# A change to a kernel

A Trainium2 kernel in Tile for eight cores. Each change is traced through the code before it is run; then its result is given, and at the end why.

## The inputs

From the reference program:

~~~python
kernel_name = 'mk_recurrent_d1_jaxref_r8_1aa4d4'
_drawn_inputs = setup_float32
def setup_float32(seed: int=0):
    np.random.seed(seed)
    _w = jnp.asarray
    def _L0_attn_setup():
        import jax, jax.numpy as jnp
        import numpy as np
        DIM = 128
        DIM_HEADS = 128
        HEADS = 8
        DHEAD = DIM_HEADS // HEADS
        EPS = 1e-06
        def _l2norm(t, axis=-1):
            n = jnp.sqrt(jnp.sum(t * t, axis=axis, keepdims=True))
            return t / jnp.maximum(n, 1e-12)
        key = jax.random.key(0)
        k1, k2, k3 = jax.random.split(key, 3)
        x = jax.random.normal(k1, (8, 512, DIM), dtype=jnp.float32)
        norm_weight = jnp.ones((DIM,), dtype=jnp.float32)
        w_qkv = jax.random.normal(k2, (3 * DIM_HEADS, DIM), dtype=jnp.float32) * (1.0 / np.sqrt(DIM))
        temperature = jnp.zeros((HEADS, 1, 1), dtype=jnp.float32)
        w_out = jax.random.normal(k3, (DIM, DIM_HEADS), dtype=jnp.float32) * (1.0 / np.sqrt(DIM_HEADS))
        return {'x': x, 'norm_weight': norm_weight, 'w_qkv': w_qkv, 'temperature': temperature, 'w_out': w_out}
    _L0_attn_in = _L0_attn_setup()
    def _L0_ffn_setup():
        import jax, jax.numpy as jnp
        import numpy as np
        B, S, D, E, F = (2, 256, 128, 8, 512)
        key = jax.random.key(0)
        ks = jax.random.split(key, 4)
        return {'hidden_states': jax.random.normal(ks[0], (B, S, D), dtype=jnp.float32), 'Wr': jax.random.normal(ks[1], (D, E), dtype=jnp.float32) * (1.0 / np.sqrt(D)), 'W1': jax.random.normal(ks[2], (E, D, F), dtype=jnp.float32) * (1.0 / np.sqrt(D)), 'b1': jnp.zeros((E, F), dtype=jnp.float32), 'W2': jax.random.normal(ks[3], (E, F, D), dtype=jnp.float32) * (1.0 / np.sqrt(F)), 'b2': jnp.zeros((E, D), dtype=jnp.float32)}
    _L0_ffn_in = _L0_ffn_setup()
    _d = {'L0_attn_x': _L0_attn_in['x'], 'L0_attn_norm_weight': _L0_attn_in['norm_weight'], 'L0_attn_w_qkv': _L0_attn_in['w_qkv'], 'L0_attn_temperature': _L0_attn_in['temperature'], 'L0_attn_w_out': _L0_attn_in['w_out'], 'L0_ffn_Wr': _L0_ffn_in['Wr'], 'L0_ffn_W1': _L0_ffn_in['W1'], 'L0_ffn_b1': _L0_ffn_in['b1'], 'L0_ffn_W2': _L0_ffn_in['W2'], 'L0_ffn_b2': _L0_ffn_in['b2']}
    _x0 = _d['L0_attn_x']
    _d['L0_attn_x'] = jax.random.normal(jax.random.fold_in(jax.random.key(0), 1), (2, 1024, 128), dtype=_x0.dtype)
    del _x0
    return _d
def setup_float32(seed=0):
    import zlib
    import numpy as np
    out = dict(_drawn_inputs(seed))
    spreads = {'L0_attn_norm_weight': (1.0, 0.6),
     'L0_attn_temperature': (0.0, 2.0),
     'L0_ffn_b1': (0.0, 0.8),
     'L0_ffn_b2': (0.0, 0.8)}
    factors = {}
    for name, (base, spread) in spreads.items():
        noise = np.random.default_rng([zlib.crc32(name.encode()), seed]).standard_normal(out[name].shape)
        drawn = base * np.exp(spread * noise) if base else spread * noise
        out[name] = jnp.asarray(drawn.astype(out[name].dtype))
    for name, factor in factors.items():
        out[name] = (out[name] * factor).astype(out[name].dtype)
    return out
def setup_inputs():
    return {k: jnp.asarray(v).astype(jnp.bfloat16) for k, v in setup_float32(0).items()}
~~~

## The kernel

This version passes the check below.

~~~python
from contextlib import ExitStack
from concourse import bass, mybir
from concourse.libnrt import get_dma_mask_from_physical, logical_to_physical_core_id, PhysicalAddress
F32 = mybir.dt.float32
F16 = mybir.dt.float16
BF = mybir.dt.bfloat16
I32 = mybir.dt.int32
ACT = mybir.ActivationFunctionType
ALU = mybir.AluOpType
AX = mybir.AxisListType
ENG = mybir.EngineType
NE, FF, D, C = 8, 512, 128, 64
NS = NE * C
def input_shard_spec():
    return {"L0_attn_x": ("core_a", ("core_b", "hbm"), None)}
def kernel(tc, ins, outs):
    nc = tc.nc
    x, out = ins["L0_attn_x"], outs[0]
    wr, w1, w2 = ins["L0_ffn_Wr"], ins["L0_ffn_W1"], ins["L0_ffn_W2"]
    b1, b2 = ins["L0_ffn_b1"], ins["L0_ffn_b2"]
    wqkv, wout = ins["L0_attn_w_qkv"], ins["L0_attn_w_out"]
    nw, temp = ins["L0_attn_norm_weight"], ins["L0_attn_temperature"]
    V, S, G, T = nc.vector, nc.scalar, nc.gpsimd, nc.tensor
    with (
        tc.sbuf_pool(name="wk", bufs=1) as wk,
        tc.psum_pool(name="ps", bufs=8) as psp,
        tc.manual_schedule(engines={ENG.PE, ENG.Activation, ENG.DVE, ENG.Pool, ENG.SP}),
    ):
        def mm(o, l, r, **k):
            k.setdefault("start", True)
            k.setdefault("stop", True)
            T.matmul(o, lhsT=l, rhs=r, **k)
        def psum(shape, dt, name):
            return psp.tile(shape, dt, name=name, tag="ps")
        def sb(shape, dt, name):
            return wk.tile(shape, dt, name=name)
        x_sb = sb([128, 2, D], BF, "x_sb")
        wr_sb = sb([128, NE], BF, "wr_sb")
        wq_sb = sb([128, 3, D], BF, "wq_sb")
        wo_sb = sb([64, 2, D], BF, "wo_sb")
        b1w = sb([16, FF], BF, "b1w")
        b2r = sb([NE, D], BF, "b2r")
        nw_sb = sb([128, 1], BF, "nw_sb")
        tp_sb = sb([128, 1], BF, "tp_sb")
        w1_sb = [sb([128, 2, FF], BF, f"w1_{k}") for k in range(4)]
        w2_sb = [sb([128, 2, 4, D], BF, f"w2_{k}") for k in range(4)]
        nc.sync.dma_start(out=x_sb[:], in_=x.rearrange("o (p j) d -> p (o j) d", j=2))
        nc.sync.dma_start(out=wr_sb[:], in_=wr[:, :])
        nc.sync.dma_start(out=wq_sb[:], in_=wqkv.rearrange("(p t) c -> p t c", t=3))
        b1v = b1[:, :]
        for k in range(4):
            nc.sync.dma_start(out=w1_sb[k][:], in_=w1[2 * k:2 * k + 2].rearrange("e d f -> d e f"))
            if k == 0:
                nc.sync.dma_start(out=b1w[:, 0:FF - 1], in_=bass.AP(tensor=b1v.tensor, offset=b1v.offset,
                                                                   ap=[[1, 2], [FF, NE], [1, FF - 1]]))
            if k == 1:
                tv = temp[:, :, 0]
                nc.sync.dma_start(out=tp_sb[:], in_=bass.AP(tensor=tv.tensor, offset=tv.offset, ap=[[1, 8], [0, 16], [1, 1]]))
        nc.sync.dma_start(out=wo_sb[:], in_=wout.rearrange("(p t) c -> p t c", t=2))
        nc.sync.dma_start(out=b2r[:], in_=b2[:, :])
        for k in range(2):
            nc.sync.dma_start(out=w2_sb[k][:], in_=w2[2 * k:2 * k + 2].rearrange("e (p c) d -> p e c d", c=4))
        NP = 34
        gall = sb([128, 8, NP], F32, "gall")
        every = sb([128, 8, 2 * D], BF, "every")
        ident = sb([128, 128], BF, "ident")
        ones = sb([128, 128], BF, "ones")
        nones = sb([128, 128], BF, "nones")
        cm = sb([128, 128], BF, "cm")
        tri = sb([128, 128], BF, "tri")
        eps = sb([128, 2], F32, "eps")
        ee = sb([128, 1], F32, "ee")
        ev = sb([128, 2], F32, "ev")
        ncap = sb([1, 1], F32, "ncap")
        G.dma_start(out=nw_sb[:], in_=nw.rearrange("(p o) -> p o", o=1))
        V.memset(ident[:], 1.0)
        V.memset(eps[:, 0:1], 1e-5)
        V.memset(eps[:, 1:2], 1e-11)
        V.memset(tri[:], -1.0)
        V.memset(cm[:], 1.0 / 128.0)
        V.memset(ones[:], 1.0)
        V.memset(nones[:], -1.0)
        V.memset(ee[:], 2.718281828459045)
        V.memset(ev[:], -0.5)
        V.memset(ncap[:], -float(C))
        V.memset(every[:, 1:8, :], 0.0)
        pid = V.partition_id()
        bsel = V.snap(pid - pid % 4).with_bounds(min_val=0, max_val=4)
        warm = sb([1, 2], F32, "warm")
        S.activation(warm[:, 0:1], eps[0:1, 0:1], ACT.Sqrt)
        G.affine_select(out=ident[:], in_=ident[:], compare_op=ALU.is_equal, fill=0.0, base=0,
                        pattern=[[-1, 128]], channel_multiplier=1)
        base = sb([1, 2, NE], BF, "base")
        G.iota(base[:], pattern=[[0, 2], [-256, NE]], base=2048, channel_multiplier=0, allow_small_or_imprecise_dtypes=True)
        G.affine_select(out=tri[:], in_=tri[:], compare_op=ALU.is_ge, fill=0.0, base=-1,
                        pattern=[[1, 128]], channel_multiplier=-1)
        ion = sb([128, NE, C], F16, "ion")
        G.iota(ion[:], pattern=[[-256, NE], [-1, C]], base=2048, channel_multiplier=0, allow_small_or_imprecise_dtypes=True)
        eb = sb([16, 2, 2, 4, C], BF, "eb")
        def fill_eb(fn, h):
            for q in range(2):
                i0 = 8 * q + 4 * h
                fn(eb[:, h, q], ident[0:16, i0:i0 + 4].rearrange("a (b o) -> a b o", o=1).broadcast_to([16, 4, C]))
        fill_eb(S.copy, 0)
        bl8 = sb([128, 8], BF, "bl8")
        G.memset(bl8[:], 1.0)
        G.affine_select(out=bl8[:], in_=bl8[:], compare_op=ALU.is_ge, fill=0.0, base=0,
                        pattern=[[-16, 8]], channel_multiplier=1)
        G.affine_select(out=bl8[:], in_=bl8[:], compare_op=ALU.is_ge, fill=0.0, base=15,
                        pattern=[[16, 8]], channel_multiplier=-1)
        first_exchange = ExitStack()
        cc = first_exchange.enter_context(tc.collective(replica_groups=[list(range(8))], shared_outs=[gall[:]], sems=1))
        nwf = sb([128, 1], F32, "nwf")
        G.tensor_copy(nwf[:], nw_sb[:])
        fill_eb(G.tensor_copy, 1)
        st = sb([128, 2, 6], F32, "st")
        mv = sb([128, 2, 2], F32, "mv")
        mean, var = mv[:, :, 0], mv[:, :, 1]
        pp = psum([128, 2, NE], F32, "p_p")
        pxT = psum([128, 256], BF, "p_xT")
        pw = psum([128, NE], F32, "p_w")
        for j in range(2):
            T.transpose(pxT[:, j * 128:(j + 1) * 128], x_sb[:, j, :], ident[:])
            V.bn_stats(st[:, j, :], x_sb[:, j, :])
        mm(pw[:], cm[:], wr_sb[:])
        mm(pp[:], ones[0:1, :], base[:], stop=False)
        xT = sb([128, 256], BF, "xT")
        S.copy(xT[:], pxT[:])
        wrc = sb([128, 2, NE], BF, "wrc")
        wrf = sb([128, NE], F32, "wrf")
        xc = sb([128, 2, D], BF, "xc")
        V.bn_aggr(mv[:, 0, :], st[:, 0, :])
        V.tensor_tensor(wrc[:, 0, :], wr_sb[:], pw[:], ALU.subtract)
        V.bn_aggr(mv[:, 1, :], st[:, 1, :])
        V.tensor_tensor(wrf[:], wr_sb[:], pw[:], ALU.subtract)
        V.tensor_scalar(xc[:, 0, :], x_sb[:, 0, :], mv[:, 0, 0:1], None, ALU.subtract)
        V.tensor_tensor(wrc[:, 1, :], wrf[:], wrc[:, 0, :], ALU.subtract)
        V.tensor_scalar(xc[:, 1, :], x_sb[:, 1, :], mv[:, 1, 0:1], None, ALU.subtract)
        pwT = psum([128, 3, D], BF, "p_wT")
        for t in range(3):
            T.transpose(pwT[:, t, :], wq_sb[:, t, :], ident[:])
        pl = psum([128, 2, NE], F32, "p_l")
        for j in range(2):
            for i in range(2):
                mm(pl[:, j, :], xT[:, j * 128:(j + 1) * 128], wrc[:, i, :], start=i == 0, stop=i == 1)
        pxc = psum([128, 256], BF, "p_xcT")
        for j in range(2):
            T.transpose(pxc[:, j * 128:(j + 1) * 128], xc[:, j, :], ident[:])
        sd = sb([128, 2, 2], F32, "sd")
        S.activation(sd[:, 0, :], var, ACT.Sqrt, bias=eps[:, 0:1])
        S.activation(sd[:, 1, :], var, ACT.Sqrt, bias=eps[:, 1:2], scale=1.0 + 1e-6)
        wT = sb([128, 3 * D], BF, "wT")
        wTv = wT[:].rearrange("c (p t) -> c t p", t=3)
        S.mul(wTv[:, :, 0:86], pwT[:, :, 0:86], nwf[:])
        xcT = sb([128, 256], BF, "xcT")
        S.copy(xcT[:], pxc[:])
        lc = sb([128, 2, NE], F32, "lc")
        S.copy(lc[:], pl[:])
        mx = sb([128, 2, 1], F32, "mx")
        V.reduce_max(mx[:, :, 0], pl[:], axis=AX.X)
        rs = sb([128, 2, 2], F32, "rs")
        V.reciprocal(rs[:], sd[:])
        mask = sb([128, 2, NE], BF, "mask")
        V.tensor_tensor(mask[:], pl[:], mx[:].broadcast_to([128, 2, NE]), ALU.is_equal)
        mm(pp[:], tri[:], mask[:], start=False, stop=False)
        mm(pp[:, 1, :], nones[:], mask[:, 0, :], start=False)
        pct = psum([1, NE], F32, "p_ct")
        for j in range(2):
            mm(pct[:], ones[:, 0:1], mask[:, j, :], start=j == 0, stop=j == 1)
        xn = sb([128, 2, D], BF, "xn")
        for j in range(2):
            V.tensor_scalar(xn[:, j, :], xc[:, j, :], rs[:, 0, j:j + 1], None, ALU.mult)
        over = sb([1, NE], F32, "over")
        flag = sb([1, 1], F32, "flag")
        S.activation(over[:], pct[:], ACT.Relu, bias=ncap[:], accum_out=flag[:])
        cd = sb([128, 2, NE], F32, "cd")
        code = sb([128, 2], F32, "code")
        for j in range(2):
            V.tensor_tensor_reduce(out=cd[:, j, :], in0=pp[:, j, :], in1=mask[:, j, :], scale=1.0, scalar=0.0,
                                   op0=ALU.mult, op1=ALU.max, accum_out=code[:, j:j + 1])
        def bank(ph, h, cp):
            mm(ph[:], b1w[:, 2 * cp:FF - 1:4], eb[:, h], stop=False)
        phs = {}
        pqk = [psum([128, 2 * D], F32, f"p_qk{j}") for j in range(2)]
        qk = sb([128, 2, 2, D], BF, "qk")
        for j in range(2):
            mm(pqk[j][:], xcT[:, j * 128:(j + 1) * 128], wT[:, 0:2 * D])
            S.mul(qk[:, j].rearrange("p t c -> p (t c)"), pqk[j][:], rs[:, 1, j:j + 1])
        phs[0, 0] = psum([128, 2, 256], F32, "ph00")
        bank(phs[0, 0], 0, 0)
        S.mul(wTv[:, :, 86:128], pwT[:, :, 86:128], nwf[:])
        S.activation(warm[:, 1:2], eps[0:1, 0:1], ACT.Gelu)
        oh = sb([128, 2, NS], BF, "oh")
        ionf = ion[:].rearrange("p e c -> p (e c)")
        def one_hot(h, j):
            s = slice(h * 256, h * 256 + 256)
            V.tensor_scalar(oh[:, j, s], ionf[:, s], code[:, j:j + 1], None, ALU.is_equal)
        sq = sb([128, 2, 2, D], BF, "sq")
        one_hot(0, 0)
        one_hot(0, 1)
        one_hot(1, 0)
        for j in range(2):
            V.tensor_mul(sq[:, j], qk[:, j], qk[:, j])
        one_hot(1, 1)
        own = sb([128, 2, 1], F32, "own")
        far = sb([128, 2, 16], F32, "far")
        onb = sb([128, 2, 16], F32, "onb")
        G.tensor_tensor(own[:, :, 0], bl8[:, 0:2], bl8[:, 2:4], ALU.add)
        G.tensor_tensor(own[:, :, 0], own[:, :, 0], bl8[:, 4:6], ALU.add)
        G.tensor_tensor(own[:, :, 0], own[:, :, 0], bl8[:, 6:8], ALU.add)
        G.tensor_scalar(far[:], own[:].broadcast_to([128, 2, 16]), 1e14, -1e14, ALU.mult, ALU.add)
        G.tensor_scalar(onb[:], own[:].broadcast_to([128, 2, 16]), -1e30, 1e30, ALU.mult, ALU.add)
        G.tensor_scalar(onb[:], onb[:], 1.0, None, ALU.max)
        ly = sb([128, 2, NE], F32, "ly")
        for j in range(2):
            G.tensor_scalar(ly[:, j, :], lc[:, j, :], mx[:, j, :], rs[:, 0, j:j + 1], ALU.subtract, ALU.mult)
        tpf = sb([128, 1], F32, "tpf")
        G.tensor_copy(tpf[:], tp_sb[:])
        et = sb([128, 1], F32, "et")
        G.tensor_tensor(et[:], ee[:], tpf[:], ALU.pow)
        def gather(ps, o_, h):
            for j in range(2):
                mm(ps[:], xn[:, j, :], o_[:, j, h * 256:(h + 1) * 256], start=j == 0, stop=j == 1)
        psel = [psum([128, 256], F32, f"p_sel{h}") for h in range(2)]
        gather(psel[0], oh, 0)
        pS = psum([128, 32], F32, "p_s")
        pN = psum([128, 2], F32, "p_n")
        for j in range(2):
            for g in range(4):
                s = slice(32 * g, 32 * g + 32)
                mm(pS[s, :], qk[:, j, 0, s], qk[:, j, 1, s], start=j == 0, stop=j == 1)
        for t in range(2):
            for j in range(2):
                mm(pN[:, t:t + 1], sq[:, j, t, :], ones[:, 0:1], start=j == 0, stop=j == 1)
        gather(psel[1], oh, 1)
        pay = sb([128, NP], F32, "pay")
        V.tensor_tensor(pay[:, 0:32], pS[:], far[:].rearrange("p b j -> p (b j)"), ALU.add)
        V.tensor_copy(pay[:, 32:34], pN[:])
        inc = cc.remote_dma_broadcast_einops(gall[:], pay[:], remote_sem=cc.sems[0], repeat="R p f -> S p R f")
        V.tensor_copy(w2_sb[2][0:1, 0, 0, 0:1], pay[0:1, 0:1])
        nc.sync.dma_start(out=w2_sb[2][:], in_=w2[4:6].rearrange("e (p c) d -> p e c d", c=4))
        for h in range(2):
            nc.sync.dma_start(out=w2_sb[3][:, h], in_=w2[6 + h].rearrange("(p c) d -> p c d", c=4))
        xs = sb([128, NS], BF, "xs")
        for h in range(2):
            V.tensor_copy(xs[:, h * 256:h * 256 + 256], psel[h][:])
        accd = sb([128, 2, D], BF, "accd")
        G.memset(accd[:], 0.0)
        cc.wait_inc(cc.sems[0], inc, acquire=[gall[:]])
        first_exchange.close()
        th = sb([128, 2, NE], F32, "th")
        S.activation(th[:], ly[:], ACT.Tanh, scale=0.5)
        ht = sb([128, 2, 4, 256], BF, "ht")
        def up(ph, ht_, xs_, h, cp):
            for q in range(2):
                c = 2 * cp + q
                for e in range(4 * h, 4 * h + 4):
                    s = slice((e - 4 * h) * C, (e - 4 * h) * C + C)
                    mm(ph[:, q, s], w1_sb[e // 2][:, e % 2, c::4], xs_[:, e * C:e * C + C], start=False,
                       stop=q == 1 and e % 4 == 3)
            S.activation(ht_[:, h, 2 * cp:2 * cp + 2, :], ph[:], ACT.Gelu)
        def transposed(po_, o_, q):
            for k in range(2):
                for j in range(2):
                    T.transpose(po_[:, k, j, :], o_[:, j, (2 * q + k) * 128:(2 * q + k + 1) * 128], ident[:])
        oht = sb([128, 4, 2, 128], BF, "oht")
        vT = sb([128, 256], BF, "vT")
        woT = sb([128, D], BF, "woT")
        poh = [psum([128, 2, 2, 128], BF, f"p_oh{q}") for q in range(2)]
        transposed(poh[0], oh, 0)
        V.tensor_copy(oht[:, 0:2], poh[0][:])
        up(phs[0, 0], ht, xs, 0, 0)
        phs[0, 1] = psum([128, 2, 256], F32, "ph01")
        bank(phs[0, 1], 0, 1)
        up(phs[0, 1], ht, xs, 0, 1)
        phs[1, 0] = psum([128, 2, 256], F32, "ph10")
        bank(phs[1, 0], 1, 0)
        up(phs[1, 0], ht, xs, 1, 0)
        phs[1, 1] = psum([128, 2, 256], F32, "ph11")
        bank(phs[1, 1], 1, 1)
        up(phs[1, 1], ht, xs, 1, 1)
        pv = psum([128, 256], F32, "p_v")
        mm(pv[:], wT[:, 2 * D:3 * D], xcT[:])
        pwo = psum([128, 2, 64], BF, "p_wo")
        for t in range(2):
            T.transpose(pwo[:, t, :], wo_sb[:, t, :], ident[0:64, 0:64])
        transposed(poh[1], oh, 1)
        dn = sb([128, 2, NE], F32, "dn")
        ex = sb([128, 2, NE], F32, "ex")
        pm = sb([128, 2], F32, "pm")
        cf = sb([128, 2], F32, "cf")
        V.tensor_scalar(dn[:], th[:], -1.0, 1.0, ALU.mult, ALU.add)
        V.reciprocal(dn[:], dn[:])
        V.scalar_tensor_tensor(ex[:], th[:], 1.0, dn[:], ALU.add, ALU.mult)
        V.reduce_sum(pm[:], ex[:], axis=AX.X)
        gs = sb([128, NP], F32, "gs")
        n2 = sb([128, 2], F32, "n2")
        rn = sb([128, 2], F32, "rn")
        V.reduce_sum(gs[:, 32:34], gall[:, bass.ds(bsel, 4), 32:34].rearrange("p r f -> p f r"), axis=AX.X)
        V.tensor_scalar(n2[:], gs[:, 32:34], 1e-24, None, ALU.max)
        G.tensor_tensor(rn[:], n2[:], ev[:], ALU.pow)
        V.reduce_sum(gs[:, 0:32], gall[:, bass.ds(bsel, 4), 0:32].rearrange("p r f -> p f r"), axis=AX.X)
        V.reciprocal(pm[:], pm[:])
        hp = sb([128, 2], F32, "hp")
        V.tensor_scalar(hp[:], pm[:], 0.5, None, ALU.mult)
        V.tensor_tensor(cf[:], hp[:], rs[:, 1, :], ALU.mult)
        V.tensor_copy(vT[:], pv[:])
        V.tensor_copy(woT[:].rearrange("c (p t) -> c t p", t=2), pwo[:])
        rk = sb([128, 32], F32, "rk")
        V.transpose(rk[:], rn[:, 1:2].broadcast_to([128, 32]))
        rq = sb([128, 1], F32, "rq")
        V.tensor_scalar(rq[:], rn[:, 0:1], et[:], 0.5, ALU.mult, ALU.mult)
        sim = sb([128, 32], F32, "sim")
        smx = sb([128, 2], F32, "smx")
        V.tensor_tensor_reduce(out=sim[:], in0=gs[:, 0:32], in1=rk[:], scale=rq[:], scalar=-3e38, op0=ALU.mult,
                               op1=ALU.max, accum_out=smx[:, 0:1])
        V.tensor_scalar(smx[:, 1:2], smx[:, 0:1], -1.0, None, ALU.mult)
        tt = sb([128, 32], F32, "tt")
        S.activation(tt[:], sim[:], ACT.Tanh, bias=smx[:, 1:2])
        V.tensor_copy(oht[:, 2:4], poh[1][:])
        dd = sb([128, 32], F32, "dd")
        V.scalar_tensor_tensor(dd[:], tt[:], -1.0, onb[:].rearrange("p b j -> p (b j)"), ALU.mult, ALU.add)
        V.reciprocal(dd[:], dd[:])
        ex2 = sb([128, 32], F32, "ex2")
        sm = sb([128, 1], F32, "sm")
        V.scalar_tensor_tensor(ex2[:], tt[:], 1.0, dd[:], ALU.add, ALU.mult, accum_out=sm[:])
        V.reciprocal(sm[:], sm[:])
        at = sb([128, 32], BF, "at")
        V.tensor_scalar(at[:], ex2[:], sm[:], None, ALU.mult)
        y = sb([128, 4, D], BF, "y")
        def down(po, ht_, k):
            mm(po[:], eb[0:8, k // 2, 0, (2 * k) % 4:(2 * k) % 4 + 2].rearrange("a b c -> a (b c)"), b2r[:], stop=False)
            for c in range(4):
                for h in range(2):
                    s = (2 * k + h) % 4 * C
                    mm(po[h * 64:h * 64 + 64, :], ht_[:, k // 2, c, s:s + C], w2_sb[k][:, h, c, :], start=False, stop=c == 3)
        po = []
        acc = []
        for k in range(4):
            po.append(psum([128, D], F32, f"po{k}"))
            down(po[k], ht, k)
            S.copy(y[:, k, :], po[k][:])
        acc = [psum([128, D], F32, f"acc{j}") for j in range(2)]
        for j in range(2):
            mm(acc[j][:], ident[:], accd[:, j, :], stop=False)
        for k in range(3):
            for j in range(2):
                mm(acc[j][:], oht[:, k, j, :], y[:, k, :], start=False, stop=False)
        p1 = psum([128, 128], F32, "p_t1")
        for g in range(4):
            s = slice(32 * g, 32 * g + 32)
            mm(p1[s, :], at[s, :], woT[s, :])
        t1 = sb([128, 128], BF, "t1")
        V.tensor_copy(t1[:], p1[:])
        for j in range(2):
            mm(acc[j][:], oht[:, 3, j, :], y[:, 3, :], start=False)
        p3 = [psum([128, D], F32, f"p_so{j}") for j in range(2)]
        for j in range(2):
            mm(p3[j][:], vT[:, j * 128:(j + 1) * 128], t1[:])
        tz = sb([128, 2, D], F32, "tz")
        g = sb([128, 2, D], F32, "g")
        o = sb([128, 2, D], BF, "o")
        for j in range(2):
            S.activation(tz[:, j, :], acc[j][:], ACT.Tanh, scale=hp[:, j:j + 1])
        for j in range(2):
            V.scalar_tensor_tensor(tz[:, j, :], tz[:, j, :], 1.0, acc[j][:], ALU.add, ALU.mult)
        for j in range(2):
            V.scalar_tensor_tensor(g[:, j, :], p3[j][:], cf[:, j:j + 1], tz[:, j, :], ALU.mult, ALU.mult)
        for j in range(2):
            V.tensor_add(o[:, j, :], g[:, j, :], x_sb[:, j, :])
        of = o[:].rearrange("p j d -> p (j d)")
        ov = out.rearrange("b t d -> (b t d)").rearrange("(r p f) -> p r f", r=8, p=128)
        nc.sync.dma_start(out=ov[:, 0, :], in_=of)
        with tc.collective(replica_groups=[list(range(8))], shared_outs=[every[:]], sems=2) as cc:
            for arm in tc.SwitchCoreId([ENG.Pool], n=128):
                lg = arm.logical
                first, r = lg - lg % 8, lg % 8
                def phys(q):
                    return logical_to_physical_core_id(first + q, arm.node_id_4, trn_type="TRN2")
                if r:
                    pa = PhysicalAddress.from_phys(phys(0), node_id=arm.node_id_4)
                    cc.remote_dma(every[:, r, :], of, remote_sem=cc.sems[r // 4], pid=pa.pnc, routing_id=pa.rid,
                                  dma_engine_mask=get_dma_mask_from_physical(phys(r), phys(0)))
                else:
                    cc.wait_entry_barrier(synchronizes=[every[:]])
                    for half in range(2):
                        n = sum(bin(get_dma_mask_from_physical(phys(q), phys(0))).count("1")
                                for q in range(max(1, half * 4), half * 4 + 4))
                        cc.wait_inc(cc.sems[half], n, acquire=[every[:, half * 4:half * 4 + 4, :]])
        nc.sync.dma_start(out=ov[:, 1:4, :], in_=every[:, 1:4, :])
        nc.sync.dma_start(out=ov[:, 4:8, :], in_=every[:, 4:8, :])
~~~

## The check

Each version is built for the chip and then run in the instruction-level simulator with its race detector on. The run must end, and the outputs must be finite and agree with the reference within bounds. A version can fail by a data race, a semaphore race, a deadlock, NaN or inf, wrong values, a read of memory that it has not written, or a refusal by the build. The simulator fills memory that was never written with NaN and refuses most reads of bytes that still belong to an earlier tile. Tile gives a tile its slot at its first write; tiles of one tag take their slots in the order in which the code first writes them, while other ready work may be reordered; a deadlock over slots is found when the kernel is built.

## Change 1, to the kernel above

~~~diff
--- before.py
+++ after.py
@@ -38,8 +38,8 @@
         wr_sb = sb([128, NE], BF, "wr_sb")
         wq_sb = sb([128, 3, D], BF, "wq_sb")
         wo_sb = sb([64, 2, D], BF, "wo_sb")
-        b1w = sb([16, FF], BF, "b1w")
-        b2r = sb([NE, D], BF, "b2r")
+        b1w = sb([128, FF], BF, "b1w")
+        b2r = sb([128, D], BF, "b2r")
         nw_sb = sb([128, 1], BF, "nw_sb")
         tp_sb = sb([128, 1], BF, "tp_sb")
         w1_sb = [sb([128, 2, FF], BF, f"w1_{k}") for k in range(4)]
@@ -51,13 +51,13 @@
         for k in range(4):
             nc.sync.dma_start(out=w1_sb[k][:], in_=w1[2 * k:2 * k + 2].rearrange("e d f -> d e f"))
             if k == 0:
-                nc.sync.dma_start(out=b1w[:, 0:FF - 1], in_=bass.AP(tensor=b1v.tensor, offset=b1v.offset,
-                                                                   ap=[[1, 2], [FF, NE], [1, FF - 1]]))
+                nc.sync.dma_start(out=b1w[:].rearrange("(c r) f -> c r f", c=4)[:, 0:8, :],
+                                  in_=bass.AP(tensor=b1v.tensor, offset=b1v.offset, ap=[[0, 4], [FF, NE], [1, FF]]))
             if k == 1:
                 tv = temp[:, :, 0]
                 nc.sync.dma_start(out=tp_sb[:], in_=bass.AP(tensor=tv.tensor, offset=tv.offset, ap=[[1, 8], [0, 16], [1, 1]]))
         nc.sync.dma_start(out=wo_sb[:], in_=wout.rearrange("(p t) c -> p t c", t=2))
-        nc.sync.dma_start(out=b2r[:], in_=b2[:, :])
+        nc.sync.dma_start(out=b2r[0:NE, :], in_=b2[:, :])
         for k in range(2):
             nc.sync.dma_start(out=w2_sb[k][:], in_=w2[2 * k:2 * k + 2].rearrange("e (p c) d -> p e c d", c=4))
         NP = 34
@@ -96,23 +96,21 @@
                         pattern=[[1, 128]], channel_multiplier=-1)
         ion = sb([128, NE, C], F16, "ion")
         G.iota(ion[:], pattern=[[-256, NE], [-1, C]], base=2048, channel_multiplier=0, allow_small_or_imprecise_dtypes=True)
-        eb = sb([16, 2, 2, 4, C], BF, "eb")
-        def fill_eb(fn, h):
-            for q in range(2):
-                i0 = 8 * q + 4 * h
-                fn(eb[:, h, q], ident[0:16, i0:i0 + 4].rearrange("a (b o) -> a b o", o=1).broadcast_to([16, 4, C]))
-        fill_eb(S.copy, 0)
+        eb8 = sb([128, 8, 1], F32, "eb8")
+        eb = sb([128, 8, C], BF, "eb")
+        V.reduce_sum(eb8[:, :, 0], ident[:].rearrange("p (g r) -> p r g", g=4)[:, 0:8, :], axis=AX.X)
+        S.copy(eb[:], eb8[:].broadcast_to([128, 8, C]))
+        G.memset(b2r[:], 0.0)
         bl8 = sb([128, 8], BF, "bl8")
         G.memset(bl8[:], 1.0)
         G.affine_select(out=bl8[:], in_=bl8[:], compare_op=ALU.is_ge, fill=0.0, base=0,
                         pattern=[[-16, 8]], channel_multiplier=1)
         G.affine_select(out=bl8[:], in_=bl8[:], compare_op=ALU.is_ge, fill=0.0, base=15,
                         pattern=[[16, 8]], channel_multiplier=-1)
+        nwf = sb([128, 1], F32, "nwf")
+        G.tensor_copy(nwf[:], nw_sb[:])
         first_exchange = ExitStack()
         cc = first_exchange.enter_context(tc.collective(replica_groups=[list(range(8))], shared_outs=[gall[:]], sems=1))
-        nwf = sb([128, 1], F32, "nwf")
-        G.tensor_copy(nwf[:], nw_sb[:])
-        fill_eb(G.tensor_copy, 1)
         st = sb([128, 2, 6], F32, "st")
         mv = sb([128, 2, 2], F32, "mv")
         mean, var = mv[:, :, 0], mv[:, :, 1]
@@ -154,14 +152,15 @@
         S.mul(wTv[:, :, 0:86], pwT[:, :, 0:86], nwf[:])
         xcT = sb([128, 256], BF, "xcT")
         S.copy(xcT[:], pxc[:])
-        lc = sb([128, 2, NE], F32, "lc")
-        S.copy(lc[:], pl[:])
         mx = sb([128, 2, 1], F32, "mx")
         V.reduce_max(mx[:, :, 0], pl[:], axis=AX.X)
         rs = sb([128, 2, 2], F32, "rs")
         V.reciprocal(rs[:], sd[:])
         mask = sb([128, 2, NE], BF, "mask")
         V.tensor_tensor(mask[:], pl[:], mx[:].broadcast_to([128, 2, NE]), ALU.is_equal)
+        lc = sb([128, 2, NE], F32, "lc")
+        S.copy(lc[:], pl[:])
+        S.mul(wTv[:, :, 86:128], pwT[:, :, 86:128], nwf[:])
         mm(pp[:], tri[:], mask[:], start=False, stop=False)
         mm(pp[:, 1, :], nones[:], mask[:, 0, :], start=False)
         pct = psum([1, NE], F32, "p_ct")
@@ -178,17 +177,23 @@
         for j in range(2):
             V.tensor_tensor_reduce(out=cd[:, j, :], in0=pp[:, j, :], in1=mask[:, j, :], scale=1.0, scalar=0.0,
                                    op0=ALU.mult, op1=ALU.max, accum_out=code[:, j:j + 1])
-        def bank(ph, h, cp):
-            mm(ph[:], b1w[:, 2 * cp:FF - 1:4], eb[:, h], stop=False)
         phs = {}
         pqk = [psum([128, 2 * D], F32, f"p_qk{j}") for j in range(2)]
         qk = sb([128, 2, 2, D], BF, "qk")
         for j in range(2):
             mm(pqk[j][:], xcT[:, j * 128:(j + 1) * 128], wT[:, 0:2 * D])
             S.mul(qk[:, j].rearrange("p t c -> p (t c)"), pqk[j][:], rs[:, 1, j:j + 1])
-        phs[0, 0] = psum([128, 2, 256], F32, "ph00")
-        bank(phs[0, 0], 0, 0)
-        S.mul(wTv[:, :, 86:128], pwT[:, :, 86:128], nwf[:])
+        def banks(phs):
+            for h in range(2):
+                for c in (0, 2, 1, 3):
+                    r = slice(32 * c, 32 * c + 8)
+                    mm(phs[h, c // 2][:, c % 2, :], b1w[r, c::4], eb[r, 4 * h:4 * h + 4, :], start=c % 2 == 0, stop=False)
+        pv = psum([128, 256], F32, "p_v")
+        mm(pv[:], wT[:, 2 * D:3 * D], xcT[:])
+        for h in range(2):
+            for cp in range(2):
+                phs[h, cp] = psum([128, 2, 256], F32, f"ph{h}{cp}")
+        banks(phs)
         S.activation(warm[:, 1:2], eps[0:1, 0:1], ACT.Gelu)
         oh = sb([128, 2, NS], BF, "oh")
         ionf = ion[:].rearrange("p e c -> p (e c)")
@@ -196,12 +201,14 @@
             s = slice(h * 256, h * 256 + 256)
             V.tensor_scalar(oh[:, j, s], ionf[:, s], code[:, j:j + 1], None, ALU.is_equal)
         sq = sb([128, 2, 2, D], BF, "sq")
+        vT = sb([128, 256], BF, "vT")
         one_hot(0, 0)
         one_hot(0, 1)
+        V.tensor_mul(sq[:, 0], qk[:, 0], qk[:, 0])
         one_hot(1, 0)
-        for j in range(2):
-            V.tensor_mul(sq[:, j], qk[:, j], qk[:, j])
+        V.tensor_mul(sq[:, 1], qk[:, 1], qk[:, 1])
         one_hot(1, 1)
+        V.tensor_copy(vT[:], pv[:])
         own = sb([128, 2, 1], F32, "own")
         far = sb([128, 2, 16], F32, "far")
         onb = sb([128, 2, 16], F32, "onb")
@@ -264,26 +271,17 @@
                 for j in range(2):
                     T.transpose(po_[:, k, j, :], o_[:, j, (2 * q + k) * 128:(2 * q + k + 1) * 128], ident[:])
         oht = sb([128, 4, 2, 128], BF, "oht")
-        vT = sb([128, 256], BF, "vT")
         woT = sb([128, D], BF, "woT")
         poh = [psum([128, 2, 2, 128], BF, f"p_oh{q}") for q in range(2)]
         transposed(poh[0], oh, 0)
         V.tensor_copy(oht[:, 0:2], poh[0][:])
-        up(phs[0, 0], ht, xs, 0, 0)
-        phs[0, 1] = psum([128, 2, 256], F32, "ph01")
-        bank(phs[0, 1], 0, 1)
-        up(phs[0, 1], ht, xs, 0, 1)
-        phs[1, 0] = psum([128, 2, 256], F32, "ph10")
-        bank(phs[1, 0], 1, 0)
-        up(phs[1, 0], ht, xs, 1, 0)
-        phs[1, 1] = psum([128, 2, 256], F32, "ph11")
-        bank(phs[1, 1], 1, 1)
-        up(phs[1, 1], ht, xs, 1, 1)
-        pv = psum([128, 256], F32, "p_v")
-        mm(pv[:], wT[:, 2 * D:3 * D], xcT[:])
         pwo = psum([128, 2, 64], BF, "p_wo")
         for t in range(2):
             T.transpose(pwo[:, t, :], wo_sb[:, t, :], ident[0:64, 0:64])
+        V.tensor_copy(woT[:].rearrange("c (p t) -> c t p", t=2), pwo[:])
+        for h in range(2):
+            for cp in range(2):
+                up(phs[h, cp], ht, xs, h, cp)
         transposed(poh[1], oh, 1)
         dn = sb([128, 2, NE], F32, "dn")
         ex = sb([128, 2, NE], F32, "ex")
@@ -304,8 +302,6 @@
         hp = sb([128, 2], F32, "hp")
         V.tensor_scalar(hp[:], pm[:], 0.5, None, ALU.mult)
         V.tensor_tensor(cf[:], hp[:], rs[:, 1, :], ALU.mult)
-        V.tensor_copy(vT[:], pv[:])
-        V.tensor_copy(woT[:].rearrange("c (p t) -> c t p", t=2), pwo[:])
         rk = sb([128, 32], F32, "rk")
         V.transpose(rk[:], rn[:, 1:2].broadcast_to([128, 32]))
         rq = sb([128, 1], F32, "rq")
@@ -329,11 +325,13 @@
         V.tensor_scalar(at[:], ex2[:], sm[:], None, ALU.mult)
         y = sb([128, 4, D], BF, "y")
         def down(po, ht_, k):
-            mm(po[:], eb[0:8, k // 2, 0, (2 * k) % 4:(2 * k) % 4 + 2].rearrange("a b c -> a (b c)"), b2r[:], stop=False)
-            for c in range(4):
+            for c in range(-1, 4):
                 for h in range(2):
                     s = (2 * k + h) % 4 * C
-                    mm(po[h * 64:h * 64 + 64, :], ht_[:, k // 2, c, s:s + C], w2_sb[k][:, h, c, :], start=False, stop=c == 3)
+                    if c < 0:
+                        mm(po[h * 64:h * 64 + 64, :], eb[:, 2 * k + h, :], b2r[:], stop=False)
+                    else:
+                        mm(po[h * 64:h * 64 + 64, :], ht_[:, k // 2, c, s:s + C], w2_sb[k][:, h, c, :], start=False, stop=c == 3)
         po = []
         acc = []
         for k in range(4):
@@ -358,14 +356,16 @@
         for j in range(2):
             mm(p3[j][:], vT[:, j * 128:(j + 1) * 128], t1[:])
         tz = sb([128, 2, D], F32, "tz")
-        g = sb([128, 2, D], F32, "g")
+        az = sb([128, 2, D], F32, "az")
+        g = sb([128, 2, D], BF, "g")
         o = sb([128, 2, D], BF, "o")
         for j in range(2):
             S.activation(tz[:, j, :], acc[j][:], ACT.Tanh, scale=hp[:, j:j + 1])
-        for j in range(2):
-            V.scalar_tensor_tensor(tz[:, j, :], tz[:, j, :], 1.0, acc[j][:], ALU.add, ALU.mult)
-        for j in range(2):
-            V.scalar_tensor_tensor(g[:, j, :], p3[j][:], cf[:, j:j + 1], tz[:, j, :], ALU.mult, ALU.mult)
+            S.mul(az[:, j, :], acc[j][:], cf[:, j:j + 1])
+        for j in range(2):
+            V.scalar_tensor_tensor(tz[:, j, :], tz[:, j, :], 1.0, az[:, j, :], ALU.add, ALU.mult)
+        for j in range(2):
+            V.tensor_tensor(g[:, j, :], p3[j][:], tz[:, j, :], ALU.mult)
         for j in range(2):
             V.tensor_add(o[:, j, :], g[:, j, :], x_sb[:, j, :])
         of = o[:].rearrange("p j d -> p (j d)")
~~~

### Trace

1. Inventory in diff order.
 - `b1w` grows from 16 to 128 partitions (1024 B each), and `b2r` from 8 to 128 (256 B each).
 - The b1 load now writes `b1w[:].rearrange("(c r) f -> c r f", c=4)[:, 0:8, :]` from a source repeated four times. The b2 load writes `b2r[0:NE, :]`.
 - `eb` becomes [128, 8, 64], built through `eb8`. `G.memset(b2r[:], 0.0)` is new. The `nwf` copy moves ahead of the collective.
 - `lc` and the second `wTv` multiply move.
 - `bank` becomes `banks`, with K=8 matmuls at partitions 0, 64, 32, 96 into four banks. `pv` and all four `ph` tiles are written early under tag `ps`.
 - The `vT` and `woT` copies move earlier.
 - `down` adds its bias with K=128 products of `eb` and `b2r`.
 - The epilogue adds `az`, and `g` becomes bf16.

2. Expert selector.
 `eb8` sums `ident[p, 32g+r]` over g for r in 0..7. Partition 0 gives r=0, partition 33 gives r=1, partition 103 (96+7) gives r=7, and partition 40 gives all zeros. The values are exact 0 and 1.
 `ident` is finished by the earlier `G.affine_select`, and V reads it as a tracked dependency. Then `S.copy(eb[:], eb8[:].broadcast_to([128, 8, C]))` writes every partition. `eb[32c+i, e, :]` is 1 exactly when i==e, so the selector is right.

3. b1 load.
 Intended trips: c=0 fills partitions 0..7, c=1 fills 32..39, c=3 fills 96..103. The source step of 0 repeats b1, which is legal for a source.
 Does the destination pattern land there? Its dims are [32 rows, 4], [1 row, 8], [1, 512]. The second dim steps whole partitions. The Trainium skill's DMA rules say the DGE takes the partition from dim 0 only and applies later steps inside that partition's row, so such a pattern builds and runs but mis-addresses on the chip.
 Under that reading, partitions 1..7 of `b1w` would stay unwritten and neighbouring tiles would be hit. Whether the simulator follows the chip or the flat reading is not in the printed lines. This stays an open risk.

4. Upper bias matmuls.
 For h=0 the order is c=0 (`ph00` columns 0..255, start=True), c=2 (`ph01`, start=True), c=1 (`ph00` columns 256..511, start=False), c=3 (`ph01`, start=False). h=1 repeats this on `ph10` and `ph11`.
 The c=0 start clears the bank's bits, and c=1 finds its columns clear and overwrites, so the arithmetic is sound. `b1w[r, c::4]` gives 128 columns f=4m+c, matching `w1_sb[..., c::4]`. The former one-element overlap trick and its FF-1 bound are gone, and 512 columns at step 4 give 128 for each c.

5. Are two of those writes unordered on one bank?
 c=0 uses row tile 0 and c=1 row tile 32, both onto `ph00` in all four quadrants. The Trainium skill's PSUM page says that two TensorE writes from different row tiles of one tiling mode into one bank × quadrant raise the collision error. Putting c=2 between them does not separate 256-column matmuls that start a few nanoseconds apart.
 The passing `p_t1` loop also uses different row tiles, but each writes its own quadrant, so it does not cover this case. On silicon this is a hazard. Whether the race detector treats PE queue order as sufficient is not shown.

6. PSUM slots, eight of tag `ps`.
 First writes run `pxT, pw, pp, pwT, pl, pxc, pct, pqk0`, which fills eight. `pqk1` takes a slot freed by the `xT` copy or the `wrf` reader.
 `pv` and the four `ph` tiles need five more. `pwT` is freed by the second `wTv` multiply, now earlier. `pxc` and `pl` are freed by their S copies and the mask, `pct` by Relu, `pp` by the code reductions, and each `pqk` by its multiply.
 Next, `pv`, four `ph`, `psel0`, `pS` and `pN` make eight. `psel1` needs `pv` freed, and `V.tensor_copy(vT[:], pv[:])` precedes the V work that reads `pS`. No cycle forms.
 `poh0` and `pwo` use slots freed by the payload and `xs` copies, which precede them. The `up` activations release the `ph` tiles before the `po` tiles.

7. `pv` reads all of `wT[:, 2 * D:3 * D]`. Its later part comes from the multiply over 86..127, which now stands before the `pqk` loop. Writer precedes reader.

8. The b2 rows.
 Writer one is `nc.sync.dma_start(out=b2r[0:NE, :], in_=b2[:, :])`, in the opening load block. Writer two is `G.memset(b2r[:], 0.0)`, far later in the code, after `eb`.
 Which value survives on partitions 0..7? The two overlap there, and dependencies are tracked in the order the code writes them, so the memset waits for the DMA and then clears all 128 partitions. No later line writes `b2r`; the only other mention is the matmul read in `down`. The bias is therefore zero at every read.

9. Effect by hand.
 For k=0, h=0, c=-1, `mm(po[0:64, :], eb[:, 0, :], b2r[:], stop=False)` should place b2[0] in each of 64 rows, and places 0. k=1, h=1 should give b2[3], and k=3, h=1 should give b2[7]; both give 0. The start flag still initialises each half-bank, so the sums stay finite.
 b2 is drawn with spread 0.8, comparable to the expert output itself. `acc` feeds both the tanh and the product `az`, so the gated term in `g` changes at leading order for every token with a slot. The tolerance is not printed, but this is far above bf16 rounding of that term.

10. Epilogue.
 `az = acc*cf`, then (tanh+1)*az, then times `p3` equals the old product reassociated. Each V instruction has at most one PSUM input. bf16 `g` adds a small rounding.

11. Moved collective line.
 `nwf` is copied before the exchange opens. Its source load stands earlier on Pool's queue, and the semaphores and counts of both exchanges are untouched. The memset makes Pool wait for the b2 load, which waits on nothing from Pool, so there is no deadlock.

12. Weighing.
 The fault certain on every schedule is the clearing of `b2r` after its load, which gives finite outputs with the second bias missing. Two possible earlier stops remain: the row-tile pair sharing a bank (step 5) and the partition-stepping DMA destination (step 3). Both depend on how the simulator models them. The forecast is wrong values.

Verdict before the run: it gives wrong values (chance of passing: 7 in 100).

### Result

The version read memory that it had not written, or went out of bounds.

~~~text
concourse.bass_interp.WorkerFailure: Worker process crashed during simulation: 1 (exit code 1), 2 (exit code 1), 3 (exit code 1), 4 (exit code 1), 5 (exit code 1), 6 (exit code 1), 7 (exit code 1), 8 (exit code 1)
Worker 1 raised ValueError: b1w_106: access pattern [[16384, 4], [1, 4096]] at element offset 0, with 2-byte elements, spans bytes [0, 8192) of each partition, counted from the tensor's first byte there, but the tensor's bytes there are [0, 1024). On trn2 a run past the end does not wrap into the next partition: it lands on whatever is allocated after the tensor in the same one. Keep the access inside the tensor, or allocate one tensor that covers the whole range
(The other workers' errors are in this exception's `raised`, and on stderr.)
~~~

## Trying a fix

Step 3 found this: for `b1w`, [16384, 4] is the 32-row step and [1, 4096] the eight merged rows, 8192 bytes against 1024. One load per `c`, with its partitions in dim 0, cures it. Step 8's late `b2r` clearing must also move before its load.

~~~diff
--- before.py
+++ after.py
@@ -52,10 +52,11 @@
             nc.sync.dma_start(out=w1_sb[k][:], in_=w1[2 * k:2 * k + 2].rearrange("e d f -> d e f"))
             if k == 0:
-                nc.sync.dma_start(out=b1w[:].rearrange("(c r) f -> c r f", c=4)[:, 0:8, :],
-                                  in_=bass.AP(tensor=b1v.tensor, offset=b1v.offset, ap=[[0, 4], [FF, NE], [1, FF]]))
+                for c in range(4):
+                    nc.sync.dma_start(out=b1w[32 * c:32 * c + NE, :], in_=b1v)
             if k == 1:
                 tv = temp[:, :, 0]
                 nc.sync.dma_start(out=tp_sb[:], in_=bass.AP(tensor=tv.tensor, offset=tv.offset, ap=[[1, 8], [0, 16], [1, 1]]))
         nc.sync.dma_start(out=wo_sb[:], in_=wout.rearrange("(p t) c -> p t c", t=2))
+        G.memset(b2r[:], 0.0)
         nc.sync.dma_start(out=b2r[0:NE, :], in_=b2[:, :])
         for k in range(2):
@@ -101,5 +102,4 @@
         V.reduce_sum(eb8[:, :, 0], ident[:].rearrange("p (g r) -> p r g", g=4)[:, 0:8, :], axis=AX.X)
         S.copy(eb[:], eb8[:].broadcast_to([128, 8, C]))
-        G.memset(b2r[:], 0.0)
         bl8 = sb([128, 8], BF, "bl8")
         G.memset(bl8[:], 1.0)
~~~

Each of four loads covers eight partitions and 1024 bytes in each, exactly the rows that `banks` reads. The clearing of `b2r` now precedes its load, so rows 0 to 7 hold b2 and the rest zero, and of Pool's work the load waits only for an early memset. The row tiles that share a bank in step 5 remain, and may be reported. PSUM slots recount without a cycle, so a pass is more likely than not. Chance of passing: 80 in 100.

The patched version failed with a data race.

~~~text
concourse.bass_interp.WorkerRaceCondition: Worker process crashed during simulation: 1 (exit code 1), 2 (exit code 1), 3 (exit code 1), 4 (exit code 1), 5 (exit code 1), 6 (exit code 1), 7 (exit code 1), 8 (exit code 1)
Worker 1 raised bass_rust.PsumBankConflict: PSUM bank conflict (core 0): PE WRITE(ph00_256) and the earlier PE WRITE(ph00_256) both use PSUM bank 1, partitions 0-31, and nothing orders them: the earlier instruction is PE instruction #42 and engine PE is only synchronized with PE instructions through #26. PSUM collision: two Tensor Engine matmuls from different row tiles (stationary operands at SBUF partitions 0 and 32, tiling mode 32x128) write the same PSUM bank quadrant (partitions 0-127 and 0-127) without ordering. The PE array runs different row tiles of one tiling mode concurrently; on tr [cut]
[cut]
~~~

### A second try, on top of the first

The first fault is gone: the `b1w` loads run, and step 5's fault, which it hid, now shows. The cut message names two PE writes of `ph00` in PSUM bank 1, with stationary operands at SBUF partitions 0 and 32. They are the `banks` products for h=0 with c=0 and c=1: `r = slice(32 * c, 32 * c + 8)` takes the row tile from `c`, while `phs[h, c // 2]` gives both one bank over all 128 partitions. The c=2 product between them goes to `ph01` and orders nothing. The pairs c=2 and c=3, and both pairs of h=1, slip alike. A repair must give each bank one row tile. Every 32-partition replica holds all of b1 and the whole selector, so the row can follow the bank, `2 * h + c // 2`, which keeps four row tiles in use.

~~~diff
--- before.py
+++ after.py
@@ -187,5 +187,6 @@
             for h in range(2):
                 for c in (0, 2, 1, 3):
-                    r = slice(32 * c, 32 * c + 8)
+                    r = 32 * (2 * h + c // 2)
+                    r = slice(r, r + 8)
                     mm(phs[h, c // 2][:, c % 2, :], b1w[r, c::4], eb[r, 4 * h:4 * h + 4, :], start=c % 2 == 0, stop=False)
         pv = psum([128, 256], F32, "p_v")
~~~

`ph00`, `ph01`, `ph10` and `ph11` now take rows 0, 32, 64 and 96, so no two row tiles meet in a bank, and queue order suffices for the two products of each. The values stay the same, because `b1w[r, c::4]` still selects by `c` and the replicas are equal. The later K=128 products of `up` follow in another tiling mode, as they already did in the passing kernel. What remains is a value or slot fault that the race hid, which seems unlikely. Chance of passing: 88 in 100.

The patched version passed the check.

The pass confirms the three mends together. The `b2r` move was not tested alone, and the patched version was not run on a chip. The patch cures the faults: dim 0 alone selects the load's partitions, and each bank of `banks` has one row tile. It gives up a part of the spread: the four products of one h now use two row tiles where the change used four. One row tile for each bank is one repair, not the only one: a wait that orders the two products of a bank would also keep them apart, so the "must" of the second try is too strong.

## Why change 1 failed

Two rules decide the case. By the Trainium skill's DMA page, only dim 0 of an SBUF operand selects partitions, and a later dim runs along the same partition. On a chip, by that page, the pattern builds and runs, and the excess lands in whatever is allocated after `b1w`. Rows 1 to 7 of each block would never be loaded, though `banks` reads them. The chip run itself is not run.

By the skill's PSUM page, two TensorE writes from different row tiles of one tiling mode into one bank × quadrant collide, and queue order does not keep them apart.

Before the change, `b1w[:, 0:FF - 1]` spread partitions only through dim 0, with its three-dim pattern on the DRAM side. One K=16 product at row 0 filled each `ph` bank with the bias, so no second row tile wrote there.

The trace in hindsight. Step 3 found the place and the rule, then stopped at "This stays an open risk", because the simulator might read the pattern flat. It never set 8 × 1024 = 8192 bytes against 1024. Its own reading, with partitions 1 to 7 unwritten, already pointed to a read of unwritten memory in `banks`, even if the load were let through.

Step 12 ranked the `b2r` fault as the certain one, although the b1 load is issued in the opening block and `b2r` is first read in `down`. It left the faults of steps 3 and 5 to "how the simulator models them". The runs stopped at both, first the load and then the shared bank.

Steps 8 and 9 follow from the code, but their wrong values are not run: the first run stopped before any output was compared, and the first try had already moved the memset. The patched version lacks that fault, since `G.memset(b2r[:], 0.0)` precedes the b2 load.

To carry over. When a change blocks an SBUF DMA operand by a rearrange of its partitions, write out the step and count of each dim and compare the bytes after dim 0 with the tensor's row. If they exceed the row, the access leaves the tensor, and the partitions it was meant for stay unwritten. When it spreads matmuls over row tiles, list the row tile, the bank and the quadrants of each, and let no two row tiles of one tiling mode write the same bank and quadrant with only queue order between them.
